# A change to a kernel

A Trainium2 kernel in raw Bass. Each change is traced through the code before it is run; then its result is given, and at the end why.

## The inputs

From the reference program:

~~~python
kernel_name = 'mk_recurrent_d1_jaxref_r8_5989d0'
_drawn_inputs = setup_inputs
def setup_inputs(seed: int=0):
    np.random.seed(seed)
    _w = jnp.asarray
    def _L0_attn_setup():
        import jax, jax.numpy as jnp
        import numpy as np
        import math
        B, S, DM = (1, 256, 512)
        H, HKV, HD = (32, 8, 128)
        EPS = 1e-06
        NEG_INF = -1e+30
        def _alibi_slopes(n_heads: int) -> np.ndarray:
            start = 2 ** (-2 ** (-(math.log2(n_heads) - 3)))
            return np.array([start * start ** i for i in range(n_heads)], dtype=np.float32)
        def _rmsnorm(t, w):
            tf = t.astype(jnp.float32)
            inv = jax.lax.rsqrt(jnp.mean(tf * tf, axis=-1, keepdims=True) + EPS)
            return (tf * inv * w).astype(t.dtype)
        key = jax.random.key(seed)
        ks = jax.random.split(key, 5)
        std = 0.02
        return {'x': jax.random.normal(ks[0], (B, S, DM), dtype=jnp.float32), 'Wq': jax.random.normal(ks[1], (H * HD, DM), dtype=jnp.float32) * std, 'Wk': jax.random.normal(ks[2], (HKV * HD, DM), dtype=jnp.float32) * std, 'Wv': jax.random.normal(ks[3], (HKV * HD, DM), dtype=jnp.float32) * std, 'Wo': jax.random.normal(ks[4], (H * HD, DM), dtype=jnp.float32).T * (std / math.sqrt(2 * 32)), 'q_norm_w': jnp.ones((HD,), dtype=jnp.float32), 'k_norm_w': jnp.ones((HD,), dtype=jnp.float32)}
    _L0_attn_in = _L0_attn_setup()
    def _L0_ffn_setup():
        import jax, jax.numpy as jnp
        import numpy as np
        ALPHA = 32
        R = 16
        SCALING = ALPHA / R
        key = jax.random.key(seed)
        k1, k2, k3, k4 = jax.random.split(key, 4)
        B_, S, D = (4, 256, 512)
        H, r, O = (8, R, 512)
        x = jax.random.normal(k1, (B_, S, D), dtype=jnp.float32)
        A = jax.random.normal(k2, (H, r, D), dtype=jnp.float32) * 0.02
        Bm = jax.random.normal(k3, (H, O, r), dtype=jnp.float32) * 0.02
        Wr = jax.random.normal(k4, (H, D), dtype=jnp.float32) * 0.02
        br = jnp.zeros((H,), dtype=jnp.float32)
        return {'x': x, 'A': A, 'B': Bm, 'Wr': Wr, 'br': br}
    _L0_ffn_in = _L0_ffn_setup()
    _d = {'L0_attn_x': _L0_attn_in['x'], 'L0_attn_Wq': _L0_attn_in['Wq'], 'L0_attn_Wk': _L0_attn_in['Wk'], 'L0_attn_Wv': _L0_attn_in['Wv'], 'L0_attn_Wo': _L0_attn_in['Wo'], 'L0_attn_q_norm_w': _L0_attn_in['q_norm_w'], 'L0_attn_k_norm_w': _L0_attn_in['k_norm_w'], 'L0_ffn_A': _L0_ffn_in['A'], 'L0_ffn_B': _L0_ffn_in['B'], 'L0_ffn_Wr': _L0_ffn_in['Wr'], 'L0_ffn_br': _L0_ffn_in['br']}
    _x0 = _d['L0_attn_x']
    _d['L0_attn_x'] = jax.random.normal(jax.random.fold_in(jax.random.key(seed), 1), (2, 512, 512), dtype=_x0.dtype)
    del _x0
    return _d
def setup_inputs(seed=0):
    import zlib
    import numpy as np
    out = dict(_drawn_inputs(seed))
    spreads = {'L0_attn_q_norm_w': (1.0, 0.6), 'L0_attn_k_norm_w': (1.0, 0.6), 'L0_ffn_br': (0.0, 0.8)}
    factors = {'L0_attn_Wq': 8.0,
     'L0_attn_Wk': 8.0,
     'L0_attn_Wv': 8.0,
     'L0_attn_Wo': 8.0,
     'L0_ffn_A': 8.0,
     'L0_ffn_B': 8.0,
     'L0_ffn_Wr': 8.0}
    for name, (base, spread) in spreads.items():
        noise = np.random.default_rng([zlib.crc32(name.encode()), seed]).standard_normal(out[name].shape)
        drawn = base * np.exp(spread * noise) if base else spread * noise
        out[name] = jnp.asarray(drawn.astype(out[name].dtype))
    for name, factor in factors.items():
        out[name] = (out[name] * factor).astype(out[name].dtype)
    return out
~~~

## The kernel

This version passes the check below. Parts that the changes do not touch are left out, as marked.

~~~python
from contextlib import ExitStack
import numpy as np
import concourse.bass as bass
from concourse import mybir
F32 = mybir.dt.float32
F32R = mybir.dt.float32r
ALU = mybir.AluOpType
ACT = mybir.ActivationFunctionType
AX = mybir.AxisListType
P = 128
BATCH, SEQ, DM = 2, 512, 512
HEADS, GROUPS, HD = 32, 8, 128
HPG = HEADS // GROUPS
QB = SEQ // P
BLOCKS = BATCH * QB
UNITS = GROUPS * BLOCKS
KC = DM // P
QW = HPG * HD
NORMED = HPG + 1
QK = NORMED * HD
QKV = QK + HD
EXPERTS, RANK = 8, 16
LOW = EXPERTS * RANK
AW = 256
FFN_SCALE = 2.0 * EXPERTS
LN_EPS, RMS_EPS = 1e-5, 1e-6
MASKED = 1e30
HUGE = 3e38
WARMING = 21
BY_PE = BLOCKS - 1
TURNS = (QB - 1, *range(QB - 1))
SILU_SLOT = 4
REST_SLOT = 6
FINISH = {5: (0, 1), 6: (2, 3), 7: (4,), 8: (5,)}
QUAD = 32
QUADS = P // QUAD
LO_BY_DVE = (2, 3)
C_IDENT = 0
C_DIST = C_IDENT + P
C_SLOPE = C_DIST + SEQ
C_FACTOR = C_SLOPE + HEADS
C_END = C_FACTOR + GROUPS * NORMED
def constants():
    import math
    start = 2 ** (-2 ** (-(math.log2(HEADS) - 3)))
    slopes = np.array([start * start ** i for i in range(HEADS)], dtype=np.float32)
    c = np.zeros((P, C_END), np.float32)
    c[:, C_IDENT:C_DIST] = np.eye(P)
    d = np.arange(P)[:, None] + (SEQ - P) - np.arange(SEQ)[None, :]
    c[:, C_DIST:C_SLOPE] = np.where(d < 0, MASKED, d)
    c[:, C_SLOPE:C_FACTOR] = slopes
    f = np.ones((GROUPS, NORMED))
# ... lines 53 to 55 left out
def counter(per_unit):
    n = len(per_unit)
    def value(g, t, e):
        return g * sum(per_unit) + (t // n) * sum(per_unit) + sum(per_unit[:t % n]) + e
    return value
ONE = counter([1] * BLOCKS)
TWO = counter([2] * BLOCKS)
PER_HEAD = counter([HPG] * BLOCKS)
PER_KEY_BLOCK = counter([i + 1 for i in range(QB)] * BATCH)
PER_BATCH = counter(([1] + [0] * (QB - 1)) * BATCH)
LO_POOL = counter([1, 2, 3, QB - len(LO_BY_DVE)] * BATCH)
LO_DVE = counter([0, 0, 0, len(LO_BY_DVE)] * BATCH)
WRITTEN = counter([16 * QUADS] * BLOCKS)
MOVED = counter([16] * BLOCKS)
K_AND_Q_LO = counter(([1] + [2] * (QB - 1)) * BATCH)
def keys_of(t):
    return t % QB + 1
def build(nc, x, wqkv, wo, aw, bt, br, qkw, consts, y):
    with ExitStack() as ctx:
        def sb(name, shape, dt=F32):
            return ctx.enter_context(nc.sbuf_tensor(name, [P, *shape], dt))
        def psum(name, shape):
            return ctx.enter_context(nc.psum_tensor(name, [P, *shape], F32))
        def sem(name):
            return ctx.enter_context(nc.semaphore(name))
# ... lines 81 to 87 left out
        w_hi, w_lo = (sb(f"w_{p}", [KC, QKV], F32R) for p in ("hi", "lo"))
# ... lines 89 to 99 left out
        turning = nc.dram_tensor("turning", (2, QUADS, P, SEQ), F32, kind="Internal").ap()
# ... lines 101 to 154 left out
        w_loaded = sem("w_loaded")
# ... lines 156 to 164 left out
        xt_turned = sem("xt_turned")
        xt_hi_done = sem("xt_hi_done")
        xt_lo_done = sem("xt_lo_done")
        aw_zeroed = sem("aw_zeroed")
        ffn_hi_done = sem("ffn_hi_done")
        ffn_lo_done = sem("ffn_lo_done")
        low_done = sem("low_done")
        logits_done = sem("logits_done")
        route_done = sem("route_done")
        route_inv_done = sem("route_inv_done")
        low_scaled = sem("low_scaled")
        low_turned = sem("low_turned")
        lt_hi_done = sem("lt_hi_done")
        lt_lo_done = sem("lt_lo_done")
        gate_in_done = sem("gate_in_done")
        gate_in_kept = sem("gate_in_kept")
        gate_done = sem("gate_done")
        w_hi_done = sem("w_hi_done")
        w_lo_done = sem("w_lo_done")
        wo_hi_done = sem("wo_hi_done")
        wo_lo_done = sem("wo_lo_done")
        slope_set = sem("slope_set")
        factor_set = sem("factor_set")
        qkv_ready = sem("qkv_ready")
        squares_ready = sem("squares_ready")
        sums_ready = sem("sums_ready")
        mean_sq_ready = sem("mean_sq_ready")
        inv_rms_ready = sem("inv_rms_ready")
        inv_ready = sem("inv_ready")
        qk_norm_ready = sem("qk_norm_ready")
        v_hi_ready = sem("v_hi_ready")
        v_lo_ready = sem("v_lo_ready")
        qk_turned = sem("qk_turned")
        qk_hi_ready = sem("qk_hi_ready")
        k_full_ready = sem("k_full_ready")
# ... lines 200 to 205 left out
        probs_ready = sem("probs_ready")
        probs_squared = sem("probs_squared")
        probs_written = sem("probs_written")
        probs_moved = sem("probs_moved")
# ... lines 210 to 224 left out
        def pipeline(eng, slot):
            with eng.Fori(0, GROUPS - 1) as g:
                for t in range(3, BLOCKS + 3):
                    slot(g, t, GROUPS)
            for t in range(3, BLOCKS + 3):
                slot(GROUPS - 1, t, 1)
        def here(t, left):
            return 0 <= t < BLOCKS * left
        def by_pe(t, left):
            return left == 1 and t == BY_PE
        def moved_block(t, j):
            return moved[t % 2][:, :, j * P:(j + 1) * P]
        def by_quad(part, j):
            return part[:, j, :].rearrange("p (a n) -> p a n", a=QUADS)
        def mixed(u, left):
            return mixed_by_head if by_pe(u, left) else mixed_by_quad
        def o_part(part, u, left):
            by_head = part[:, :, :]
            return by_head if by_pe(u, left) else by_head.rearrange("p h (a n) -> p h a n", a=QUADS)
        def out_bank(u, left):
            return qkv_ps[:, 0, :] if left == 1 and u == BLOCKS - 2 else out_ps[:, :]
        block = ctx.enter_context(nc.Block())
        @block.sync
        def _(sp):
            def load_x(t):
                sp.dma_start(x_sb[:, t, :], x[t * P:(t + 1) * P, :]).then_inc(x_loaded[t], 16)
            def load_w(c):
                sp.dma_start(w_raw[:, c, :], wqkv[0:1, :, c * QKV:(c + 1) * QKV].rearrange("a p n -> p (a n)")).then_inc(w_first[c], 16)
# ... lines 253 to 269 left out
            def move_probs(g, t):
                i, to = t % QB, moved[t % 2]
                sp.wait_ge(probs_squared, TWO(g, t, 2))
                n = (i + 1) * P
                for q in range(QUADS):
                    sp.dma_start(turning[t % 2, q, :, 0:n].rearrange("(k r) n -> r k n", k=QUADS),
                                 squared[q * QUAD:(q + 1) * QUAD, :, 0:n]).then_inc(probs_written, 16)
                sp.wait_ge(probs_written, WRITTEN(g, t, 16 * QUADS))
                sp.dma_start(to[:, :, 0:n], turning[t % 2, :, :, 0:n].rearrange("q p n -> p q n")).then_inc(probs_moved, 16)
            def next_w(g, chunks):
                sp.wait_ge(w_lo_done, g * KC + KC)
                for c in chunks:
                    sp.dma_start(w_raw[:, c, :], wqkv[bass.ds(g + 1, 1), :, c * QKV:(c + 1) * QKV].rearrange("a p n -> p (a n)")).then_inc(w_loaded, 16)
            def next_wo(g, half):
                sp.wait_ge(wo_lo_done, g * HPG + HPG)
                sp.dma_start(wo_raw[:, 2 * half:2 * half + 2, :].rearrange("p c n -> p (c n)"),
                             wo[bass.ds(g + 1, 1), :, 2 * half * DM:2 * (half + 1) * DM].rearrange("a p n -> p (a n)")).then_inc(wo_loaded, 16)
            def slot(g, t, left):
                if here(t, left) and not by_pe(t, left):
                    move_probs(g, t)
                if left > 1 and t in (3, 4):
                    next_w(g, range(2 * (t - 3), 2 * (t - 3) + 2))
                if left > 1 and t in (6, 7):
                    next_wo(g, t - 6)
                if left == 1 and t == 3:
                    sp.wait_ge(w_lo_done, GROUPS * KC)
                    sp.dma_start(w_raw[:, :, :].rearrange("p c n -> p (c n)").rearrange("p (t n) -> p t n", n=DM),
                                 x[0:(BLOCKS - 2) * P, :].rearrange("(t p) n -> p t n", p=P)).then_inc(x_again, 16)
                if left == 1 and t == 5:
                    sp.wait_ge(wo_lo_done, GROUPS * HPG)
                    sp.dma_start(wo_raw[:, 0:2, :], x[(BLOCKS - 2) * P:BLOCKS * P, :].rearrange("(t p) n -> p t n", p=P)).then_inc(x_again, 16)
# ... lines 301 to 314 left out
        def _(pool):
# ... lines 316 to 318 left out
            def inverse_std(t):
                pool.wait_ge(var_done, t + 1)
                nc.gpsimd.tensor_tensor(rstd[:, t:t + 1], var_eps[:, t:t + 1], minus_half[:, 0:1], ALU.pow).then_inc(rstd_done, 1)
            def split_w(group, chunks=range(KC)):
                for c in chunks:
                    pool.wait_ge(w_hi_done, group * KC + (c + 1))
                    nc.gpsimd.tensor_tensor(w_lo[:, c, :], w_raw[:, c, :], w_hi[:, c, :].bitcast(F32),
                                            ALU.subtract).then_inc(w_lo_done, 1)
            def split_wo(group, heads):
                for h in heads:
                    pool.wait_ge(wo_hi_done, group * HPG + (h + 1))
                    nc.gpsimd.tensor_tensor(wo_lo[:, h, :], wo_raw[:, h, :], wo_hi[:, h, :].bitcast(F32),
                                            ALU.subtract).then_inc(wo_lo_done, 1)
            def inverse_rms(g, u):
                pool.wait_ge(mean_sq_ready, ONE(g, u, 1))
                nc.gpsimd.tensor_tensor(inv_rms[:, :], mean_sq[:, :], minus_half[:, 0:NORMED],
                                        ALU.pow).then_inc(inv_rms_ready, 1)
            def turned_lo(g, t):
                for j in range(t % QB + 1):
                    if t % QB < QB - 1 or j not in LO_BY_DVE:
                        pool.wait_ge(pt_hi_ready, PER_KEY_BLOCK(g, t, j + 1))
                        nc.gpsimd.tensor_tensor(by_quad(pt_lo, j), moved_block(t, j), by_quad(pt_hi, j).bitcast(F32),
                                                ALU.subtract).then_inc(pt_lo_by_pool, 1)
            def finish_y(m):
                if m == 0:
                    pool.wait_ge(gate_done, 1)
                    pool.wait_ge(x_again, 32)
                pool.wait_ge(acc_ready, 1 + ONE(GROUPS - 1, m, 1))
                nc.gpsimd.tensor_tensor(acc[:, m, :], acc[:, m, :], gate[:, m, :], ALU.mult).then_inc(gated_ready, 1)
                pool.wait_ge(gated_ready, m + 1)
                nc.gpsimd.tensor_tensor(acc[:, m, :], acc[:, m, :], x_late[m], ALU.add).then_inc(y_ready, 1)
            def start_last_y():
                for k, m in enumerate((BLOCKS - 2, BLOCKS - 1)):
                    nc.gpsimd.tensor_tensor(acc[:, m, :], acc[:, m, :], gate[:, m, :], ALU.mult).then_inc(rest_gated, 1)
                    pool.wait_ge(rest_gated, k + 1)
                    nc.gpsimd.tensor_tensor(x_late[m], x_late[m], acc[:, m, :], ALU.add).then_inc(rest_ready, 1)
            def slot(g, t, left):
                w_due = t % BLOCKS in (5, 6) and here(t - t % BLOCKS + BLOCKS, left)
                if w_due and t % BLOCKS == 6:
                    split_w(g + 1, range(1, KC))
                if t % BLOCKS == 2 and here(t, left) and t > 2:
                    split_wo(g + t // BLOCKS, range(0, HPG))
                if here(t - 1, left) and not by_pe(t - 1, left):
                    turned_lo(g, t - 1)
                if w_due and t % BLOCKS == 5:
                    split_w(g + 1, range(0, 1))
                if here(t + 2, left):
                    inverse_rms(g, t + 2)
                if left == 1:
                    for m in FINISH.get(t, ()):
                        finish_y(m)
                    if t == REST_SLOT:
                        start_last_y()
            inverse_std(0)
            split_w(0, range(1))
            inverse_std(1)
            inverse_std(2)
            inverse_rms(0, 0)
            for t in range(3, 6):
                inverse_std(t)
            inverse_rms(0, 1)
            for t in range(6, BLOCKS):
                inverse_std(t)
            split_wo(0, range(0, 2))
            inverse_rms(0, 2)
            inverse_rms(0, 3)
            split_wo(0, range(2, HPG))
            turned_lo(0, 0)
            slot(0, 2, GROUPS)
            pipeline(pool, slot)
        @block.scalar
        def _(act):
            def split_w(group, chunks):
                if 0 in chunks:
                    act.wait_ge(w_loaded, group * 16 * KC)
                for c in chunks:
                    nc.scalar.activation(w_hi[:, c, :], w_raw[:, c, :], ACT.Copy).then_inc(w_hi_done, 1)
            def split_first_w(chunks):
                for c in chunks:
                    act.wait_ge(w_first[c], 16)
                    nc.scalar.activation(w_hi[:, c, :], w_raw[:, c, :], ACT.Copy).then_inc(w_hi_done, 1)
            def split_wo(group, heads):
                act.wait_ge(wo_loaded, group * 32 + 16)
                for h in heads:
                    nc.scalar.activation(wo_hi[:, h, :], wo_raw[:, h, :], ACT.Copy).then_inc(wo_hi_done, 1)
            def turned_x_hi(t):
                act.wait_ge(xt_turned, t + 1)
                nc.scalar.activation(xt_hi[:, :, t * P:(t + 1) * P],
                                     turn_ps[:, t % 2, :].rearrange("p (c n) -> p c n", c=KC),
                                     ACT.Copy).then_inc(xt_hi_done, 1)
            def route_exp(p):
                act.wait_ge(logits_done, 2 * p + 2)
                for b in range(2):
                    nc.scalar.activation(route[:, b, :], logits[:, b, :], ACT.Exp, bias=logit_max[:, b:b + 1], scale=-1.0,
                                         accum_out=route_sum[:, b:b + 1]).then_inc(route_done, 1)
            def turned_low_hi(p):
                act.wait_ge(low_turned, p + 1)
                nc.scalar.activation(lt_hi[:, p % 2, :, :], lt_ps[p], ACT.Copy).then_inc(lt_hi_done, 1)
            def keep_gate_in(t):
                act.wait_ge(gate_in_done, t + 1)
                nc.scalar.activation(gate[:, t, :], gate_ps[t][:, :], ACT.Copy, scale=FFN_SCALE).then_inc(gate_in_kept, 1)
            def gates():
                nc.scalar.activation(gate[:, :, :], gate[:, :, :], ACT.Silu).then_inc(gate_done, 1)
            def exponentials(g, t, heads):
                n = keys_of(t) * P
                for h in heads:
                    act.wait_ge(biased_ready, PER_HEAD(g, t, h + 1))
                    nc.scalar.activation(probs[:, h, 0:n], probs[:, h, 0:n], ACT.Exp, bias=neg_max[:, h:h + 1],
                                         scale=-1.0, accum_out=total[:, h:h + 1]).then_inc(exp_ready, 1)
            def normalize_probs(g, t, heads):
                n = keys_of(t) * P
                act.wait_ge(recip_ready, TWO(g, t, heads[0] // 2 + 1))
                for h in heads:
                    nc.scalar.activation(probs[:, h, 0:n], probs[:, h, 0:n], ACT.Copy,
                                         scale=recip[:, h:h + 1]).then_inc(probs_ready, 1)
            def mixed_hi(g, u, left):
                act.wait_ge(mix_ready, ONE(g, u, 1))
                nc.scalar.activation(o_part(o_hi, u, left), mixed(u, left), ACT.Copy).then_inc(o_hi_ready, 1)
            def turned_qk_hi(g, u):
                b, ui = u // QB % BATCH, u % QB
                q_ps, k_ps = turn_ps[:, 0, :], turn_ps[:, 1, 0:P]
                act.wait_ge(qk_turned, TWO(g, u, 1))
                nc.scalar.activation(q_hi[:, :] if ui > 0 else q_full[:, :], q_ps, ACT.Copy, scale=qkw_sb[:, 0:1]).then_inc(qk_hi_ready, 1)
                act.wait_ge(qk_turned, TWO(g, u, 2))
                if ui == 0:
                    nc.scalar.activation(k_full[:, :], k_ps, ACT.Copy, scale=qkw_sb[:, 1:2]).then_inc(k_full_ready, 1)
                nc.scalar.activation(k_hi[:, b, ui * P:(ui + 1) * P], k_ps, ACT.Copy, scale=qkw_sb[:, 1:2]).then_inc(qk_hi_ready, 1)
            def square_qk(g, u):
                act.wait_ge(qkv_ready, ONE(g, u, 1))
                nc.scalar.activation(squares[:, :, :].rearrange("p h d -> p (h d)"), qkv_flat[:, 0:QK],
                                     ACT.Square).then_inc(squares_ready, 1)
            def value_hi(g, u):
                nc.scalar.activation(v_hi[:, u // QB % BATCH, u % QB, :], v_ps, ACT.Copy).then_inc(v_hi_ready, 1)
            def moved_hi(g, t):
                act.wait_ge(probs_moved, MOVED(g, t, 16))
                if t > 0:
                    act.wait_ge(mix_ready, ONE(g, t, 0))
                for j in range(t % QB + 1):
                    nc.scalar.activation(by_quad(pt_hi, j), moved_block(t, j), ACT.Copy).then_inc(pt_hi_ready, 1)
            def turned_hi(n):
                act.wait_ge(probs_turned, n + 1)
                nc.scalar.activation(pt_hi[:, TURNS[n], :], turn_ps[:, n % 2, :], ACT.Copy).then_inc(pt_hi_ready, 1)
            def slot(g, t, left):
                w_due = t % BLOCKS in (5, 6) and here(t - t % BLOCKS + BLOCKS, left)
                wo_due = t % BLOCKS == 2 and here(t, left) and t > 2
                if here(t, left):
                    exponentials(g, t, range(0, 2))
                if w_due and t % BLOCKS == 6:
                    split_w(g + 1, range(1, 2))
                if here(t, left):
                    normalize_probs(g, t, range(0, 2))
                    exponentials(g, t, range(2, HPG))
                if w_due and t % BLOCKS == 6:
                    split_w(g + 1, range(2, 3))
                if wo_due:
                    act.wait_ge(out_ready, ONE(g, t - 2, 0))
                    split_wo(g + t // BLOCKS, range(0, 2))
                if here(t - 2, left) and not by_pe(t - 2, left):
                    mixed_hi(g, t - 2, left)
                if here(t, left):
                    normalize_probs(g, t, range(2, HPG))
                if w_due and t % BLOCKS == 6:
                    split_w(g + 1, range(3, KC))
                if wo_due:
                    split_wo(g + t // BLOCKS, range(2, HPG))
                if here(t + 1, left):
                    turned_qk_hi(g, t + 1)
                if here(t - 1, left) and not by_pe(t - 1, left):
                    moved_hi(g, t - 1)
                if here(t + 2, left):
                    square_qk(g, t + 2)
                    value_hi(g, t + 2)
                if w_due and t % BLOCKS == 5:
                    split_w(g + 1, range(0, 1))
                if left == 1:
                    if t == SILU_SLOT:
                        gates()
                    if t == BLOCKS:
                        for n in range(QB):
                            turned_hi(n)
                        mixed_hi(g, BLOCKS - 1, left)
            split_first_w(range(0, 1))
            turned_x_hi(0)
            split_first_w(range(1, KC))
            turned_x_hi(1)
            act.wait_ge(ffn_loaded, 16)
            act.wait_ge(aw_zeroed, 3)
            nc.scalar.activation(aw_hi[:, :, 0:LOW + EXPERTS], aw_raw[:, :, :], ACT.Copy).then_inc(ffn_hi_done, 1)
            square_qk(0, 0)
            value_hi(0, 0)
            act.wait_ge(bt_loaded, 16)
            nc.scalar.activation(bt_hi, bt_raw, ACT.Copy).then_inc(ffn_hi_done, 1)
            route_exp(0)
            turned_x_hi(2)
            turned_x_hi(3)
            square_qk(0, 1)
            value_hi(0, 1)
            turned_low_hi(0)
            act.wait_ge(small_loaded, 48)
            turned_qk_hi(0, 0)
            turned_x_hi(4)
# ... lines 520 to 528 left out
            split_wo(0, range(0, 2))
            square_qk(0, 2)
            value_hi(0, 2)
            keep_gate_in(1)
            turned_x_hi(6)
            turned_x_hi(7)
            keep_gate_in(2)
            keep_gate_in(3)
            route_exp(2)
            exponentials(0, 1, range(0, 2))
            route_exp(3)
            exponentials(0, 1, range(2, HPG))
            normalize_probs(0, 1, range(0, 2))
            turned_qk_hi(0, 2)
            normalize_probs(0, 1, range(2, HPG))
            turned_low_hi(2)
            split_wo(0, range(2, HPG))
            square_qk(0, 3)
            value_hi(0, 3)
            keep_gate_in(4)
            turned_low_hi(3)
            keep_gate_in(5)
            keep_gate_in(6)
            keep_gate_in(7)
            moved_hi(0, 0)
            slot(0, 2, GROUPS)
            pipeline(act, slot)
        @block.vector
        def _(dve):
            nc.vector.memset(aw_hi[:, 0, :].bitcast(F32), 0.0).then_inc(aw_zeroed, 1)
            nc.vector.memset(aw_hi[:, 1:KC, :].bitcast(F32), 0.0).then_inc(aw_zeroed, 1)
            nc.vector.memset(aw_lo.bitcast(F32), 0.0).then_inc(aw_zeroed, 1)
            def moments_of(t):
                dve.wait_ge(x_loaded[t], 16)
                nc.vector.bn_stats(bn[:, t, :], x_sb[:, t, :]).then_inc(bn_done, 1)
                dve.wait_ge(bn_done, t + 1)
                nc.vector.bn_aggr(moments[:, t, :], bn[:, t, :]).then_inc(moments_done, 1)
                dve.wait_ge(moments_done, t + 1)
                nc.vector.tensor_scalar(var_eps[:, t:t + 1], moments[:, t, 1:2], LN_EPS, None, ALU.add).then_inc(var_done, 1)
            def normalize_x(t):
                dve.wait_ge(rstd_done, t + 1)
                nc.vector.tensor_scalar(x_sb[:, t, :], x_sb[:, t, :], moments[:, t, 0:1], rstd[:, t:t + 1],
                                        ALU.subtract, ALU.mult).then_inc(xn_done, 1)
            def split_first_w(c):
                dve.wait_ge(w_hi_done, c + 1)
                dve.wait_ge(w_lo_done, c)
                nc.vector.tensor_tensor(w_lo[:, c, :], w_raw[:, c, :], w_hi[:, c, :].bitcast(F32),
                                        ALU.subtract).then_inc(w_lo_done, 1)
            def turned_x_lo(t):
                dve.wait_ge(xt_hi_done, t + 1)
                nc.vector.tensor_tensor(xt_lo[:, :, t * P:(t + 1) * P],
                                        turn_ps[:, t % 2, :].rearrange("p (c n) -> p c n", c=KC),
                                        xt_hi[:, :, t * P:(t + 1) * P].bitcast(F32), ALU.subtract).then_inc(xt_lo_done, 1)
            def router_logits(p):
                dve.wait_ge(low_done, p + 1)
                for b in range(2):
                    nc.vector.tensor_tensor_reduce(logits[:, b, :], low_ps[p % 2][:, b, LOW:LOW + EXPERTS], br_sb[:, :],
                                                   -1.0, HUGE, ALU.add, ALU.min, logit_max[:, b:b + 1]).then_inc(logits_done, 1)
            def scale_low(p):
                dve.wait_ge(route_done, 2 * p + 2)
                nc.vector.reciprocal(route_inv[:, :], route_sum[:, :]).then_inc(route_inv_done, 1)
                dve.wait_ge(route_inv_done, p + 1)
                for b in range(2):
                    nc.vector.scalar_tensor_tensor(
                        out=low[:, p % 2, b, :].rearrange("p (e r) -> p e r", e=EXPERTS),
                        in0=low_ps[p % 2][:, b, 0:LOW].rearrange("p (e r) -> p e r", e=EXPERTS), scalar=route_inv[:, b:b + 1],
                        in1=route[:, b, :].unsqueeze(2).broadcast_to([P, EXPERTS, RANK]),
                        op0=ALU.mult, op1=ALU.mult).then_inc(low_scaled, 1)
            def turned_low_lo(p):
                dve.wait_ge(lt_hi_done, p + 1)
                nc.vector.tensor_tensor(lt_lo[:, p % 2, :, :], lt_ps[p], lt_hi[:, p % 2, :, :].bitcast(F32),
                                        ALU.subtract).then_inc(lt_lo_done, 1)
            def set_slope(g, t):
                if t > 0:
                    dve.wait_ge(biased_ready, PER_HEAD(g, t, 0))
                col = (g + t // BLOCKS) * HPG
                nc.vector.tensor_copy(slope[:, :], cst[:, bass.ds(col + C_SLOPE, HPG)]).then_inc(slope_set, 1)
                dve.wait_ge(slope_set, g + (t // BLOCKS + 1))
            def set_factor(g, u):
                if u > 0:
                    dve.wait_ge(inv_ready, ONE(g, u, 0))
                col = (g + u // BLOCKS) * NORMED
                nc.vector.tensor_copy(factor[:, :], cst[:, bass.ds(col + C_FACTOR, NORMED)]).then_inc(factor_set, 1)
            def bias(g, t, h):
                n = keys_of(t) * P
                dve.wait_ge(scores_ready, PER_HEAD(g, t, h + 1))
                dve.sem_inc(scores_taken, 1)
                nc.vector.tensor_tensor_reduce(
                    probs[:, h, 0:n], score_ps[:, h % 2, 0:n], cst[:, C_DIST + SEQ - n:C_DIST + SEQ],
                    slope[:, h:h + 1], HUGE, ALU.add, ALU.min, neg_max[:, h:h + 1]).then_inc(biased_ready, 1)
            def reciprocals(g, t, h):
                dve.wait_ge(exp_ready, PER_HEAD(g, t, h + 2))
                nc.vector.reciprocal(recip[:, h:h + 2], total[:, h:h + 2]).then_inc(recip_ready, 1)
            def square_probs(g, t, h):
                n = keys_of(t) * P
                dve.wait_ge(probs_ready, PER_HEAD(g, t, h + 2))
                if t > 0 and h == 0:
                    dve.wait_ge(probs_written, WRITTEN(g, t, 0))
                if t >= 2 and h == 2:
                    dve.wait_ge(pt_lo_by_pool, LO_POOL(g, t - 1, 0))
                blocks = squared[:, :, :].rearrange("p k (j h n) -> p h j k n", j=QB, h=HPG)
                nc.vector.transpose(blocks[:, h:h + 2, 0:keys_of(t), :, :],
                                    probs[:, h:h + 2, 0:n].rearrange("p h (j k n) -> p h j k n", k=QUADS, n=QUAD)).then_inc(probs_squared, 1)
            def turned_qk_lo(g, u):
                b, ui = u // QB % BATCH, u % QB
                ks = slice(ui * P, (ui + 1) * P)
                q_ps, k_ps = turn_ps[:, 0, :], turn_ps[:, 1, 0:P]
                if ui > 0:
                    dve.wait_ge(qk_hi_ready, TWO(g, u, 1))
                    nc.vector.scalar_tensor_tensor(out=q_lo[:, :], in0=q_ps, scalar=qkw_sb[:, 0:1], in1=q_hi[:, :].bitcast(F32),
                                                   op0=ALU.mult, op1=ALU.subtract).then_inc(qk_lo_ready, 1)
                dve.wait_ge(qk_hi_ready, TWO(g, u, 2))
                nc.vector.scalar_tensor_tensor(out=k_lo[:, b, ks], in0=k_ps, scalar=qkw_sb[:, 1:2], in1=k_hi[:, b, ks].bitcast(F32),
                                               op0=ALU.mult, op1=ALU.subtract).then_inc(qk_lo_ready, 1)
            def mixed_lo(g, u, left):
                dve.wait_ge(o_hi_ready, ONE(g, u, 1))
                nc.vector.tensor_tensor(o_part(o_lo, u, left), mixed(u, left), o_part(o_hi, u, left).bitcast(F32),
                                        ALU.subtract).then_inc(o_lo_ready, 1)
            def mean_square(g, u):
                dve.wait_ge(squares_ready, ONE(g, u, 1))
                nc.vector.tensor_reduce(sums[:, :], squares[:, :, :], AX.X, ALU.add).then_inc(sums_ready, 1)
                dve.wait_ge(sums_ready, ONE(g, u, 1))
                nc.vector.tensor_scalar(mean_sq[:, :], sums[:, :], 1.0 / HD, RMS_EPS, ALU.mult, ALU.add).then_inc(mean_sq_ready, 1)
            def value_lo(g, u):
                b, ui = u // QB % BATCH, u % QB
                dve.wait_ge(v_hi_ready, ONE(g, u, 1))
                nc.vector.tensor_tensor(v_lo[:, b, ui, :], v_ps, v_hi[:, b, ui, :].bitcast(F32), ALU.subtract).then_inc(v_lo_ready, 1)
            def normalize_qk(g, u):
                dve.wait_ge(inv_rms_ready, ONE(g, u, 1))
                dve.wait_ge(factor_set, g + (u // BLOCKS + 1))
                nc.vector.tensor_tensor(inv[:, :], inv_rms[:, :], factor[:, :], ALU.mult).then_inc(inv_ready, 1)
                dve.wait_ge(inv_ready, ONE(g, u, 1))
                nc.vector.tensor_tensor(qk_norm[:, :, :], qkv_flat[:, 0:QK].rearrange("p (h d) -> p h d", h=NORMED),
                                        inv[:, :].unsqueeze(2).broadcast_to([P, NORMED, HD]), ALU.mult).then_inc(qk_norm_ready, 1)
            def moved_lo(g, t):
                for j in LO_BY_DVE:
                    dve.wait_ge(pt_hi_ready, PER_KEY_BLOCK(g, t, j + 1))
                    nc.vector.tensor_tensor(by_quad(pt_lo, j), moved_block(t, j), by_quad(pt_hi, j).bitcast(F32),
                                            ALU.subtract).then_inc(pt_lo_by_dve, 1)
            def turned_lo(n):
                j = TURNS[n]
                dve.wait_ge(pt_hi_ready, PER_KEY_BLOCK(GROUPS - 1, BY_PE, n + 1))
                nc.vector.tensor_tensor(pt_lo[:, j, :], turn_ps[:, n % 2, :], pt_hi[:, j, :].bitcast(F32),
                                        ALU.subtract).then_inc(pt_lo_by_dve, 1)
            def add_out(g, u, left):
                m = u % BLOCKS
                dve.wait_ge(out_ready, ONE(g, u, 1))
                nc.vector.tensor_tensor(acc[:, m, :], out_bank(u, left), acc[:, m, :], ALU.add).then_inc(acc_ready, 1)
            def last_y(m, k, share, cols):
                dve.wait_ge(rest_ready, m - (BLOCKS - 2) + 1)
                dve.wait_ge(out_ready, ONE(GROUPS - 1, BLOCKS - 2, k + 1))
                nc.vector.tensor_tensor(acc[:, m, cols], share, gate[:, m, cols], ALU.mult).then_inc(share_gated, 1)
                dve.wait_ge(share_gated, k + 1)
                nc.vector.tensor_tensor(acc[:, m, cols], acc[:, m, cols], x_late[m][:, cols], ALU.add).then_inc(last_y_ready, 1)
            def slot(g, t, left):
                if t % BLOCKS == 0 and here(t, left):
                    set_slope(g, t)
                if here(t, left):
                    bias(g, t, 0)
                    bias(g, t, 1)
                    reciprocals(g, t, 0)
                    bias(g, t, 2)
                    bias(g, t, 3)
                    if not by_pe(t, left):
                        square_probs(g, t, 0)
                if here(t - 3, left) and not (left == 1 and t > BLOCKS):
                    add_out(g, t - 3, left)
                if here(t, left):
                    reciprocals(g, t, 2)
                if here(t - 2, left) and not by_pe(t - 2, left):
                    mixed_lo(g, t - 2, left)
                if here(t, left) and not by_pe(t, left):
                    square_probs(g, t, 2)
                if here(t + 1, left):
                    turned_qk_lo(g, t + 1)
                if here(t - 1, left) and (t - 1) % QB == QB - 1 and not by_pe(t - 1, left):
                    moved_lo(g, t - 1)
                if here(t + 2, left):
                    if (t + 2) % BLOCKS == 0:
                        set_factor(g, t + 2)
                    mean_square(g, t + 2)
                    value_lo(g, t + 2)
                    normalize_qk(g, t + 2)
                if left == 1 and t == BLOCKS:
                    turned_lo(0)
                    turned_lo(1)
                    last_y(BLOCKS - 2, 0, out_bank(BLOCKS - 2, left), slice(0, DM))
                    turned_lo(2)
                    turned_lo(3)
                    mixed_lo(g, BLOCKS - 1, left)
                    for k, cols in enumerate(halves):
                        last_y(BLOCKS - 1, k + 1, score_ps[:, k, 0:DM // 2], cols)
            moments_of(0)
            normalize_x(0)
            moments_of(1)
            turned_x_lo(0)
            split_first_w(1)
            normalize_x(1)
            split_first_w(2)
            split_first_w(3)
# ... lines 729 to 732 left out
            moments_of(2)
            mean_square(0, 0)
            normalize_x(2)
            value_lo(0, 0)
            dve.wait_ge(small_loaded, 48)
            set_factor(0, 0)
            set_slope(0, 0)
            normalize_qk(0, 0)
            moments_of(3)
            router_logits(0)
# ... lines 743 to 749 left out
            moments_of(5)
            mean_square(0, 1)
            turned_low_lo(0)
            normalize_x(4)
            normalize_x(5)
            value_lo(0, 1)
            turned_qk_lo(0, 0)
            normalize_qk(0, 1)
            bias(0, 0, 0)
            bias(0, 0, 1)
# ... lines 760 to 765 left out
            moments_of(6)
            reciprocals(0, 0, 0)
            moments_of(7)
            turned_qk_lo(0, 1)
            reciprocals(0, 0, 2)
            turned_low_lo(1)
            normalize_x(6)
            normalize_x(7)
            square_probs(0, 0, 0)
            mean_square(0, 2)
            value_lo(0, 2)
            turned_x_lo(6)
            normalize_qk(0, 2)
            turned_x_lo(7)
            router_logits(2)
            square_probs(0, 0, 2)
            bias(0, 1, 0)
            bias(0, 1, 1)
            scale_low(2)
            router_logits(3)
            bias(0, 1, 2)
            bias(0, 1, 3)
            reciprocals(0, 1, 0)
            scale_low(3)
            turned_qk_lo(0, 2)
            reciprocals(0, 1, 2)
            turned_low_lo(2)
            mean_square(0, 3)
            value_lo(0, 3)
            turned_low_lo(3)
            square_probs(0, 1, 0)
            square_probs(0, 1, 2)
            normalize_qk(0, 3)
            dve.wait_ge(acc_ready, 1)
            slot(0, 2, GROUPS)
            pipeline(dve, slot)
        @block.tensor
        def _(pe):
            def three(out, a_hi, a_lo, b_hi, b_lo, start, stop):
                pe.matmul(out, a_hi, b_hi, start=start, stop=False)
                pe.matmul(out, a_hi, b_lo, start=False, stop=False)
                return pe.matmul(out, a_lo, b_hi, start=False, stop=stop)
            def project(g, t, chunks=range(KC)):
                m = t % BLOCKS
                rows = slice(m * P, (m + 1) * P)
                if 0 in chunks:
                    if t > 0:
                        pe.wait_ge(qk_norm_ready, ONE(g, t - 1, 1))
                        pe.wait_ge(v_lo_ready, ONE(g, t - 1, 1))
                    if t < 2:
                        pe.wait_ge(xt_lo_done, t + 1)
                for c in chunks:
                    if m == 0:
                        pe.wait_ge(w_lo_done, (g + t // BLOCKS) * KC + (c + 1))
                    for bank, lo, hi in ((0, 0, QW), (1, QW, QKV)):
                        last = three(qkv_ps[:, bank, 0:hi - lo], xt_hi[:, c, rows], xt_lo[:, c, rows],
                                     w_hi[:, c, lo:hi], w_lo[:, c, lo:hi], c == 0, c == KC - 1)
                if KC - 1 in chunks:
                    last.then_inc(qkv_ready, 1)
            def turn_x(t):
                pe.wait_ge(xn_done, t + 1)
                if t == 4:
                    pe.wait_ge(qk_hi_ready, 1)
                elif t == 5:
                    pe.wait_ge(qk_lo_ready, 1)
                elif t >= 6:
                    pe.wait_ge(qk_lo_ready, t - 4)
                elif t >= 2:
                    pe.wait_ge(xt_lo_done, t - 1)
                for c in range(KC):
                    tr = pe.transpose(turn_ps[:, t % 2, c * P:(c + 1) * P], x_sb[:, t, c * P:(c + 1) * P], ident)
                tr.then_inc(xt_turned, 1)
            def low_ranks(p):
                if p == 0:
                    pe.wait_ge(ffn_lo_done, 1)
                if p >= 2:
                    pe.wait_ge(gate_in_kept, p + 1)
                pe.wait_ge(xt_lo_done, 2 * p + 2)
                for b in range(2):
                    rows = slice((2 * p + b) * P, (2 * p + b + 1) * P)
                    for c in range(KC):
                        last = three(low_ps[p % 2][:, b, :], xt_hi[:, c, rows], xt_lo[:, c, rows],
                                     aw_hi[:, c, :], aw_lo[:, c, :], c == 0, c == KC - 1)
                last.then_inc(low_done, 1)
            def turn_low(p):
                pe.wait_ge(low_scaled, 2 * p + 2)
                if p == 1:
                    pe.wait_ge(biased_ready, PER_HEAD(0, 0, 3))
                elif p >= 2:
                    pe.wait_ge(biased_ready, PER_HEAD(0, 1, p + 1))
                for b in range(2):
                    tr = pe.transpose(lt_ps[p][:, b, :], low[:, p % 2, b, :], ident)
                tr.then_inc(low_turned, 1)
# ... lines 859 to 871 left out
            def scores(g, t, h):
# ... lines 873 to 882 left out
                if t % QB == 0:
                    last = pe.matmul(out, q_full[:, hs], k_full[:, :], start=True, stop=True)
                else:
                    last = three(out, q_hi[:, hs], q_lo[:, hs], k_hi[:, b, 0:n], k_lo[:, b, 0:n], True, True)
                last.then_inc(scores_ready, 1)
            def turn_q(g, u):
                pe.wait_ge(qk_norm_ready, ONE(g, u, 1))
                if u < 3:
                    pe.wait_ge(xt_lo_done, (4, 6, BLOCKS)[u])
                else:
                    pe.wait_ge(qk_lo_ready, K_AND_Q_LO(g, u, 0))
                for h in range(HPG):
                    tr = pe.transpose(turn_ps[:, 0, h * P:(h + 1) * P], qk_norm[:, h, :], ident)
                tr.then_inc(qk_turned, 1)
            def turn_k(g, u):
                pe.transpose(turn_ps[:, 1, 0:P], qk_norm[:, HPG, :], ident).then_inc(qk_turned, 1)
            def turn_probs(n):
                j = TURNS[n]
                if n >= 2:
                    pe.wait_ge(pt_lo_by_dve, LO_DVE(GROUPS - 1, BY_PE, n - 1))
                if n == 0:
                    pe.wait_ge(probs_ready, PER_HEAD(GROUPS - 1, BY_PE, HPG))
                for h in range(HPG):
                    tr = pe.transpose(turn_ps[:, n % 2, h * P:(h + 1) * P], probs[:, h, j * P:(j + 1) * P], ident)
                tr.then_inc(probs_turned, 1)
            def mix(g, u, left):
# ... lines 909 to 912 left out
                for n in range(i + 1):
                    j = TURNS[n] if by_pe(u, left) else n
                    if by_pe(u, left):
                        pe.wait_ge(pt_lo_by_dve, LO_DVE(g, u, n + 1))
                    elif i == QB - 1 and j in LO_BY_DVE:
                        pe.wait_ge(pt_lo_by_dve, LO_DVE(g, u, j - LO_BY_DVE[0] + 1))
                    else:
                        pe.wait_ge(pt_lo_by_pool, LO_POOL(g, u, j + 1))
                    last = three(mix_ps[:, :], v_hi[:, b, j, :], v_lo[:, b, j, :], pt_hi[:, j, :], pt_lo[:, j, :], n == 0, n == i)
                last.then_inc(mix_ready, 1)
            def out(g, u, left):
                bank = out_bank(u, left)
                pe.wait_ge(o_lo_ready, ONE(g, u, 1))
                if not (left == 1 and u == BLOCKS - 2):
                    pe.wait_ge(acc_ready, 1 + ONE(g, u - 1, 1))
                for h in range(HPG):
                    if u % BLOCKS == 0:
                        pe.wait_ge(wo_lo_done, (g + u // BLOCKS) * HPG + (h + 1))
                    last = three(bank, o_hi[:, h, :], o_lo[:, h, :], wo_hi[:, h, :], wo_lo[:, h, :], h == 0, h == HPG - 1)
                last.then_inc(out_ready, 1)
            def last_out(g, u):
                pe.wait_ge(o_lo_ready, ONE(g, u, 1))
                pe.wait_ge(biased_ready, PER_HEAD(g, u, HPG))
                for k, cols in enumerate(halves):
                    for h in range(HPG):
                        last = three(score_ps[:, k, 0:DM // 2], o_hi[:, h, :], o_lo[:, h, :],
                                     wo_hi[:, h, cols], wo_lo[:, h, cols], h == 0, h == HPG - 1)
                    last.then_inc(out_ready, 1)
            def slot(g, t, left):
                if here(t, left):
                    scores(g, t, 0)
                    scores(g, t, 1)
                if here(t - 3, left) and not (left == 1 and t > BLOCKS):
                    out(g, t - 3, left)
                if here(t, left):
                    scores(g, t, 2)
                    scores(g, t, 3)
                if here(t - 2, left) and not by_pe(t - 2, left):
                    mix(g, t - 2, left)
                if here(t + 1, left):
                    turn_q(g, t + 1)
                    turn_k(g, t + 1)
                if here(t + 2, left):
                    project(g, t + 2)
                if left == 1 and t == BLOCKS:
                    turn_probs(0)
                    turn_probs(1)
                    out(g, BLOCKS - 2, left)
                    turn_probs(2)
                    turn_probs(3)
                    mix(g, BLOCKS - 1, left)
                    last_out(g, BLOCKS - 1)
# ... lines 965 to 1018 left out
def kernel(L0_attn_x, L0_attn_Wq, L0_attn_Wk, L0_attn_Wv, L0_attn_Wo, L0_attn_q_norm_w, L0_attn_k_norm_w,
# ... lines 1020 to 1022 left out
    def by_group(w, heads):
        return np.asarray(w).reshape(GROUPS, heads * HD, KC, P).transpose(0, 3, 2, 1)
# ... lines 1025 to 1040 left out
    args = [nc.dram_tensor(name, a.shape, mybir.dt.from_np(a.dtype), kind="ExternalInput").ap() for name, a in arrays.items()]
    y = nc.dram_tensor("y", (BLOCKS * P, DM), F32, kind="ExternalOutput").ap()
# ... lines 1043 to 1046 left out
~~~

## The check

Each version is built for the chip and then run in the instruction-level simulator with its race detector on. The run must end, and the outputs must be finite and agree with the reference within bounds. A version can fail by a data race, a semaphore race, a deadlock, NaN or inf, wrong values, a read of memory that it has not written, or a refusal by the build. The simulator fills memory that was never written with NaN and refuses most reads of bytes that still belong to an earlier tile.

## Change 1, to the kernel above

~~~diff
--- before.py
+++ after.py
@@ -32,6 +32,7 @@
 SILU_SLOT = 4
 REST_SLOT = 6
 FINISH = {5: (0, 1), 6: (2, 3), 7: (4,), 8: (5,)}
+EARLY_W = 2
 QUAD = 32
 QUADS = P // QUAD
 LO_BY_DVE = (2, 3)
@@ -179,6 +180,7 @@
         gate_in_done = sem("gate_in_done")
         gate_in_kept = sem("gate_in_kept")
         gate_done = sem("gate_done")
+        w_left = sem("w_left")
         w_hi_done = sem("w_hi_done")
         w_lo_done = sem("w_lo_done")
         wo_hi_done = sem("wo_hi_done")
@@ -354,16 +356,16 @@
                     nc.gpsimd.tensor_tensor(x_late[m], x_late[m], acc[:, m, :], ALU.add).then_inc(rest_ready, 1)
             def slot(g, t, left):
                 w_due = t % BLOCKS in (5, 6) and here(t - t % BLOCKS + BLOCKS, left)
+                if here(t + 1, left):
+                    inverse_rms(g, t + 1)
                 if w_due and t % BLOCKS == 6:
-                    split_w(g + 1, range(1, KC))
+                    split_w(g + 1, range(EARLY_W, KC))
                 if t % BLOCKS == 2 and here(t, left) and t > 2:
                     split_wo(g + t // BLOCKS, range(0, HPG))
                 if here(t - 1, left) and not by_pe(t - 1, left):
                     turned_lo(g, t - 1)
                 if w_due and t % BLOCKS == 5:
-                    split_w(g + 1, range(0, 1))
-                if here(t + 2, left):
-                    inverse_rms(g, t + 2)
+                    split_w(g + 1, range(0, EARLY_W))
                 if left == 1:
                     for m in FINISH.get(t, ()):
                         finish_y(m)
@@ -381,7 +383,6 @@
                 inverse_std(t)
             split_wo(0, range(0, 2))
             inverse_rms(0, 2)
-            inverse_rms(0, 3)
             split_wo(0, range(2, HPG))
             turned_lo(0, 0)
             slot(0, 2, GROUPS)
@@ -392,6 +393,8 @@
                 if 0 in chunks:
                     act.wait_ge(w_loaded, group * 16 * KC)
                 for c in chunks:
+                    if c < EARLY_W:
+                        act.wait_ge(w_left, (group - 1) * EARLY_W + (c + 1))
                     nc.scalar.activation(w_hi[:, c, :], w_raw[:, c, :], ACT.Copy).then_inc(w_hi_done, 1)
             def split_first_w(chunks):
                 for c in chunks:
@@ -461,35 +464,33 @@
             def slot(g, t, left):
                 w_due = t % BLOCKS in (5, 6) and here(t - t % BLOCKS + BLOCKS, left)
                 wo_due = t % BLOCKS == 2 and here(t, left) and t > 2
+                if here(t + 1, left):
+                    square_qk(g, t + 1)
+                    value_hi(g, t + 1)
                 if here(t, left):
                     exponentials(g, t, range(0, 2))
                 if w_due and t % BLOCKS == 6:
-                    split_w(g + 1, range(1, 2))
+                    split_w(g + 1, range(2, 3))
                 if here(t, left):
                     normalize_probs(g, t, range(0, 2))
                     exponentials(g, t, range(2, HPG))
-                if w_due and t % BLOCKS == 6:
-                    split_w(g + 1, range(2, 3))
                 if wo_due:
                     act.wait_ge(out_ready, ONE(g, t - 2, 0))
                     split_wo(g + t // BLOCKS, range(0, 2))
-                if here(t - 2, left) and not by_pe(t - 2, left):
-                    mixed_hi(g, t - 2, left)
                 if here(t, left):
                     normalize_probs(g, t, range(2, HPG))
                 if w_due and t % BLOCKS == 6:
                     split_w(g + 1, range(3, KC))
                 if wo_due:
                     split_wo(g + t // BLOCKS, range(2, HPG))
+                if here(t - 2, left) and not by_pe(t - 2, left):
+                    mixed_hi(g, t - 2, left)
                 if here(t + 1, left):
                     turned_qk_hi(g, t + 1)
                 if here(t - 1, left) and not by_pe(t - 1, left):
                     moved_hi(g, t - 1)
-                if here(t + 2, left):
-                    square_qk(g, t + 2)
-                    value_hi(g, t + 2)
                 if w_due and t % BLOCKS == 5:
-                    split_w(g + 1, range(0, 1))
+                    split_w(g + 1, range(0, EARLY_W))
                 if left == 1:
                     if t == SILU_SLOT:
                         gates()
@@ -543,8 +544,6 @@
             normalize_probs(0, 1, range(2, HPG))
             turned_low_hi(2)
             split_wo(0, range(2, HPG))
-            square_qk(0, 3)
-            value_hi(0, 3)
             keep_gate_in(4)
             turned_low_hi(3)
             keep_gate_in(5)
@@ -612,6 +611,8 @@
             def bias(g, t, h):
                 n = keys_of(t) * P
                 dve.wait_ge(scores_ready, PER_HEAD(g, t, h + 1))
+                if t > 0 and h % 2 == 0:
+                    dve.wait_ge(probs_squared, TWO(g, t - 1, h // 2 + 1))
                 dve.sem_inc(scores_taken, 1)
                 nc.vector.tensor_tensor_reduce(
                     probs[:, h, 0:n], score_ps[:, h % 2, 0:n], cst[:, C_DIST + SEQ - n:C_DIST + SEQ],
@@ -686,29 +687,31 @@
                 if here(t, left):
                     bias(g, t, 0)
                     bias(g, t, 1)
+                if here(t + 1, left):
+                    if (t + 1) % BLOCKS == 0:
+                        set_factor(g, t + 1)
+                    mean_square(g, t + 1)
+                    value_lo(g, t + 1)
+                if here(t, left):
                     reciprocals(g, t, 0)
                     bias(g, t, 2)
                     bias(g, t, 3)
+                if here(t + 1, left):
+                    normalize_qk(g, t + 1)
+                if here(t, left):
+                    reciprocals(g, t, 2)
                     if not by_pe(t, left):
                         square_probs(g, t, 0)
                 if here(t - 3, left) and not (left == 1 and t > BLOCKS):
                     add_out(g, t - 3, left)
-                if here(t, left):
-                    reciprocals(g, t, 2)
+                if here(t, left) and not by_pe(t, left):
+                    square_probs(g, t, 2)
                 if here(t - 2, left) and not by_pe(t - 2, left):
                     mixed_lo(g, t - 2, left)
-                if here(t, left) and not by_pe(t, left):
-                    square_probs(g, t, 2)
                 if here(t + 1, left):
                     turned_qk_lo(g, t + 1)
                 if here(t - 1, left) and (t - 1) % QB == QB - 1 and not by_pe(t - 1, left):
                     moved_lo(g, t - 1)
-                if here(t + 2, left):
-                    if (t + 2) % BLOCKS == 0:
-                        set_factor(g, t + 2)
-                    mean_square(g, t + 2)
-                    value_lo(g, t + 2)
-                    normalize_qk(g, t + 2)
                 if left == 1 and t == BLOCKS:
                     turned_lo(0)
                     turned_lo(1)
@@ -790,12 +793,9 @@
             turned_qk_lo(0, 2)
             reciprocals(0, 1, 2)
             turned_low_lo(2)
-            mean_square(0, 3)
-            value_lo(0, 3)
             turned_low_lo(3)
             square_probs(0, 1, 0)
             square_probs(0, 1, 2)
-            normalize_qk(0, 3)
             dve.wait_ge(acc_ready, 1)
             slot(0, 2, GROUPS)
             pipeline(dve, slot)
@@ -820,6 +820,8 @@
                     for bank, lo, hi in ((0, 0, QW), (1, QW, QKV)):
                         last = three(qkv_ps[:, bank, 0:hi - lo], xt_hi[:, c, rows], xt_lo[:, c, rows],
                                      w_hi[:, c, lo:hi], w_lo[:, c, lo:hi], c == 0, c == KC - 1)
+                    if m == BLOCKS - 1 and c < EARLY_W:
+                        last.then_inc(w_left, 1)
                 if KC - 1 in chunks:
                     last.then_inc(qkv_ready, 1)
             def turn_x(t):
~~~

### Trace

1. The diff, in order.
 - `EARLY_W = 2` and the new semaphore `w_left`.
 - Pool slot: `inverse_rms` moves from t+2 at the end to t+1 at the head; w chunks split as 0,1 in slot 5 and 2,3 in slot 6. Prologue `inverse_rms(0, 3)` dropped.
 - ACT `split_w`: waits `w_left` for chunks 0,1. ACT slot: `square_qk`/`value_hi` become t+1 at the head (PSUM `qkv_ps`, `squares`, `v_hi`); `mixed_hi` moves behind the last `normalize_probs`; chunks regrouped. Prologue unit 3 dropped.
 - DVE `bias`: new wait on `probs_squared`. DVE slot: factor, mean square, value_lo and normalize become t+1; `square_probs(t, 0)` falls behind `reciprocals(t, 2)`; `square_probs(t, 2)` precedes `mixed_lo`. Prologue unit 3 dropped.
 - PE `project`: `w_left` increment for m == 7, c < 2.

2. `w_left` values. Only `project(g, 7)` in PE slot 5 has m == 7, so the semaphore gains 2 per group: 2 after g=0, 4 after g=1, 16 at the end. ACT slot 5 of g calls `split_w(g + 1, range(0, 2))`, waiting for `(g + 1 - 1) * 2 + c + 1`: 1 and 2 for g=0, 7 and 8 for g=3, 13 and 14 for g=6. `w_due` is false when left == 1, so the last pair is unawaited. The values match.

3. Does that increment cover every read of chunk c? `last` is the bank 1 final matmul, after the bank 0 ones of the same chunk; the Trainium skill's tensor-engine page says matmuls start and end in program order. No instruction gets two increments, because `qkv_ready` is on c == 3. Pool writes `w_lo` chunk c only after `w_hi_done` of that chunk, hence after `w_left`.

4. Chunks 2 and 3 have no `w_left` wait. The old protection was `square_qk(g, 7)` in slot 5. It now stands at the head of ACT slot 6 and waits `qkv_ready` for unit 7, before either chunk is rewritten. The raw data is present: `0 in chunks` in slot 5 waits `w_loaded` at 64*(g+1), all four DMAs. Pool's slot 6 waits count 3 and 4 within the group, in ACT's order 0,1,2,3.

5. Can ACT waiting at the end of slot 5 close a cycle? It needs `project(g, 7)`, which needs `qk_norm_ready` and `v_lo_ready` of unit 6, from DVE slot 5 in its middle. That needs Pool's `inverse_rms(6)` (head of slot 5) and ACT's `square_qk(6)` (head of slot 5). PE's preceding `mix(g, 3)` needs `turned_lo(3)` and `moved_lo(3)` of slot 4. None needs ACT past the wait. In slot 6, `project(8)` needs Pool chunks 2,3, which need ACT slot 6 chunks, the last after DVE's `reciprocals(6, 2)`; that does not depend on `project(8)`.

6. The t+1 chain in a general slot t. ACT squares unit t+1 after `project(t+1)` of PE slot t-1; DVE reduces after `bias(t, 1)`; Pool inverts; DVE normalizes after `bias(t, 3)`; PE `turn_q(t+1)` and `project(t+2)` follow. PE's scores 2,3 come before `turn_q`, so `bias(t, 3)` is not behind the normalization. For t=2, unit 3 is treated exactly once by slot 2 on each engine, replacing the dropped prologue calls; `project(0, 4)` waits for 4, delivered there. For t=7, left == 1, unit 8 is rejected by `here`. The PE prologue is left out; the old unit 3 work already needed `project(0, 3)` before slot 2.

7. Single buffers under the move. `squares`: rewritten after `qkv_ready(t+1)`, which followed `qk_norm_ready(t)`, which followed the old reduction. `mean_sq` and `inv_rms`: DVE waited `inv_rms_ready(t)` and `inv_ready(t)` beforehand. `qk_norm`: its PE readers `turn_q(t)`, `turn_k(t)` are covered by `turned_qk_lo(t)` in DVE slot t-1, through `qk_hi_ready` and `qk_turned`. `factor`: at t=7 `set_factor(g, 8)` waits `inv_ready` of unit 7 and `normalize_qk` waits the new `factor_set`.

8. PSUM banks of `qkv_ps`. ACT reads squares then v; DVE's `value_lo` waits `v_hi_ready`, its multiply waits the inverse. PE refills after both normalization and `v_lo_ready`. In the last group `out(g, 6)` in slot 8 uses bank 0, after `turn_q(7)` waited for unit 7's normalization in PE slot 6. No overlap appears.

9. `probs` reuse on DVE. `square_probs(t-1, 2)` is now closer to `bias(t, ...)`. The new waits are 2*(8g+t-1)+1 before head 0 and +2 before head 2; heads 1 and 3 follow on the same pairs. For t=2 these are 3 and 4, both emitted in the prologue; for t=8, left > 1, unit 7 was squared. Unit 7 of the last group is never squared, and no later `bias` asks for it.

10. What went when `mixed_hi`/`mixed_lo` left their place before `square_probs(t, 2)`? Formerly that transpose followed `mix(t-2)`. Sync then overwrites `moved[t % 2]` and `turning[t % 2]`, last used by unit t-2. Pool reads: `LO_POOL(g, t - 1, 0)` is awaited explicitly, and gives ACT's blocks 0,1 and the earlier `probs_moved`. For unit 3 (t=5), blocks 2 and 3 are read by ACT and DVE only. ACT's reads are closed because `moved_lo(3)` on DVE waits `pt_hi_ready` for both in slot 4.

11. DVE's own reads in `moved_lo(3)` signal `pt_lo_by_dve`, and DVE does not wait on it before `square_probs(5, 2)`. Can the DMA overtake them? Its release is the completion of a later DVE instruction. The Trainium skill's PSUM page calls VectorE's queue strict FIFO, and the vector page says the next operation does not start until the pipe empties unless let off by its hold rule; many operations and cross-engine waits (`scores_ready`, `exp_ready`, `probs_ready`) stand between. The counted semaphores of single DVE instructions, such as `LO_DVE`, already rest on ordered completion. This is the thinnest order in the change.

12. Other effects of the later `mixed_hi`. `moved_hi(t-1)` keeps its own wait for `mix_ready` of t-2. `o_hi` reuse: mixing t-2 comes after `out(t-3)` on PE, which waited `o_lo_ready`. `o_lo` reuse: `add_out(t-3)` still precedes `mixed_lo(t-2)`. `split_wo` keeps its wait for `out_ready`. No loop: `square_probs(t, 2)` needs normalizations that now come earlier than `mixed_hi`.

13. `finish_y` in Pool slot 5 now stands ahead of `inverse_rms(7)`. It needs `gate_done` (ACT slot 4), `acc_ready` of units 0,1 (DVE slots 3,4) and `x_again`, issued by sync after `move_probs(5)`. That needs `square_probs(5, 2)` of DVE slot 5, independent of Pool's later work. In slot 6, `finish_y(3)` follows the inversion that DVE needs.

14. Values: `v_hi`/`v_lo` of unit 8 are written in slot 7, after `mix(g, 3)` in slot 5; readers get unit u in slot u-1, before `mix(u)` in slot u+2. The waits in the omitted parts of `scores` and `mix` cannot be checked. No operand changes engine or memory.

15. Weighing: the riskiest reuse is early rewriting of `w_hi`, closed by `act.wait_ge(w_left, (group - 1) * EARLY_W + (c + 1))`; the `moved` reuse rests on DVE order. The omitted waits leave some doubt. The forecast is a pass.

Verdict before the run: it passes the check (chance of passing: 83 in 100).

### Result

The version passed the check. It also gave the right result on a Trainium2 chip.

## Why change 1 passed

A near version failed with a data race:

~~~text
RaceCondition: Single-core race (core 0)
WRITE(w_hi) without proper synchronization with prior op READ(w_hi) which is PE instruction #509, but this WRITE is only synchronized with PE instructions through #506.
Prior Instruction I-2991 :  PE Matmult out=[dt.float32@qkv_ps_set:[[1024, 128], [1, 512]]] in=[dt.float32r@w_hi_set:[[3072, 128], [1, 512]], dt.float32r@xt_lo_set+896:[[4096, 128], [1, 128]]] start_tensor_calc=False stop_tensor_calc=False tile_size=(128, 128) tile_position=(0, 0) 
[cut]
~~~

From that version to this one (the hunks that bear on the fault; 3 others are left out):

~~~diff
--- before.py
+++ after.py
@@ -33,4 +33,5 @@
 REST_SLOT = 6
 FINISH = {5: (0, 1), 6: (2, 3), 7: (4,), 8: (5,)}
+EARLY_W = 2
 QUAD = 32
 QUADS = P // QUAD
@@ -180,4 +181,5 @@
         gate_in_kept = sem("gate_in_kept")
         gate_done = sem("gate_done")
+        w_left = sem("w_left")
         w_hi_done = sem("w_hi_done")
         w_lo_done = sem("w_lo_done")
@@ -392,4 +394,6 @@
                     act.wait_ge(w_loaded, group * 16 * KC)
                 for c in chunks:
+                    if c < EARLY_W:
+                        act.wait_ge(w_left, (group - 1) * EARLY_W + (c + 1))
                     nc.scalar.activation(w_hi[:, c, :], w_raw[:, c, :], ACT.Copy).then_inc(w_hi_done, 1)
             def split_first_w(chunks):
@@ -489,5 +491,5 @@
                     moved_hi(g, t - 1)
                 if w_due and t % BLOCKS == 5:
-                    split_w(g + 1, range(0, 1))
+                    split_w(g + 1, range(0, EARLY_W))
                 if left == 1:
                     if t == SILU_SLOT:
@@ -819,4 +821,6 @@
                         last = three(qkv_ps[:, bank, 0:hi - lo], xt_hi[:, c, rows], xt_lo[:, c, rows],
                                      w_hi[:, c, lo:hi], w_lo[:, c, lo:hi], c == 0, c == KC - 1)
+                    if m == BLOCKS - 1 and c < EARLY_W:
+                        last.then_inc(w_left, 1)
                 if KC - 1 in chunks:
                     last.then_inc(qkv_ready, 1)
~~~

The tightest place is the early rewrite of `w_hi` in ACT slot 5. In the old kernel `square_qk(g, t + 2)` stood earlier in that slot and waited `qkv_ready` for unit 7, so `project(g, 7)` had finished with every chunk. Moved to t + 1, it waits only for unit 6.

The near version still called `split_w(g + 1, range(0, 1))` there. ACT had other waits on PE, such as `qk_turned`, but none reached into `project(g, 7)`: the message says that the write is synchronized with PE only through #506. The rest of the message fits: `w_hi_set:[[3072, 128], [1, 512]]` at no offset is chunk 0 (4 * 768 = 3072), and `xt_lo_set+896` is unit 7 (7 * 128). This is the third product of `three` in bank 0, still unordered with the ACT write.

In the passing version `act.wait_ge(w_left, (group - 1) * EARLY_W + (c + 1))` holds each early chunk. `last.then_inc(w_left, 1)` sits on the chunk's sixth and final matmul. The deciding rule is the checker's demand, in the message, that the write be synchronized with the prior read. One increment covers all six because the Trainium skill's tensor-engine page says matmuls start and complete in program order. Chunks 2 and 3 come in slot 6, after `square_qk(g, 7)` at its head.

The trace in hindsight. Steps 2 to 4 decided it: 2 increments per group, waits 1 and 2 for g=0 and 13 and 14 for g=6, coverage of both banks, and the qkv wait for chunks 2 and 3. Step 15 named the very buffer that the near version's run reports. Steps 6 and 14 left the PE prologue and the waits in `scores` and `mix` open; the pass shows that the checker found no fault there. The pair in step 11, `moved_lo(3)` and the DMA released by `square_probs(5, 2)`, shares no bytes: for unit 5 that DMA writes blocks 0 and 1 of `moved`, and `moved_lo(3)` reads blocks 2 and 3, so the pass says nothing of their order.

To carry over. To carry over: when a producer-side step such as `square_qk` moves a slot later, list what else in its old slot relied on its wait; here a weight rewrite lost its order and got it back from a semaphore on the last matmul that reads each early chunk.
